# A change to a kernel

A Trainium2 kernel in raw Bass. Each change is traced through the code before it is run; then its result is given, and at the end why.

## The inputs

From the reference program:

~~~python
kernel_name = 'mk_metaformer_d1_conv_nhwc256_r4_55d271'
~~~

The reference program's inputs, by name, type and shape:

~~~text
x: float32 [1, 16, 128, 64]
L0_conv_ln_g: float32 [64]
L0_conv_ln_b: float32 [64]
L0_conv_Wq: float32 [64, 128]
L0_conv_Wkv: float32 [64, 256]
L0_conv_Wg: float32 [64, 128]
L0_conv_bg: float32 [128]
L0_conv_Wo: float32 [128, 64]
L0_conv_bo: float32 [64]
L0_ffn_Wr: float32 [64, 8]
L0_ffn_br: float32 [8]
L0_ffn_W1: float32 [8, 64, 128]
L0_ffn_b1: float32 [8, 128]
L0_ffn_W2: float32 [8, 128, 64]
L0_ffn_b2: float32 [8, 64]
L0_ffn_gamma: float32 [64]
L0_ffn_beta: float32 [64]
~~~

## The kernel

This version passes the check below. Parts that the changes do not touch are left out, as marked.

~~~python
from contextlib import ExitStack
import concourse.bass as bass
from concourse import mybir
F32 = mybir.dt.float32
F16 = mybir.dt.float16
U32 = mybir.dt.uint32
ALU = mybir.AluOpType
ACT = mybir.ActivationFunctionType
AX = mybir.AxisListType.X
ROWS, TOK, DIM = 16, 128, 64
HEADS, HD = 8, 16
INNER = HEADS * HD
EXPERTS, HID = 8, 128
TOKENS = ROWS * TOK
CHUNK = 4
CHUNKS = ROWS // CHUNK
EPS_OUTER, EPS_LN = 1e-6, 1e-5
CAPACITY = float(-(-TOKENS * 5 // (4 * EXPERTS)))
WSCALE = 64.0
SLOT, STACK = HD, 4 * HD
SHIFT = 3 * HD
QK = HEADS * STACK
K_AT = QK + SLOT
VCOLS = 32
AHEAD = 4
UNROLL = 4
def metaformer_kernel(nc, x, ln_g, ln_b, Wq, Wkv, Wg, bg, Wo, bo, Wr, br, W1, b1, W2, b2, gamma, beta, out):
# ... lines 28 to 30 left out
    with ctx:
        def sb(name, shape, dt=F32):
            return ctx.enter_context(nc.sbuf_tensor(name, shape, dt))
        def sem(name):
            return ctx.enter_context(nc.semaphore(name))
        x_all = sb("x_all", [TOK, ROWS, DIM])
# ... lines 37 to 44 left out
        lng_b = sb("lng_b", [TOK, DIM])
        lnb_b = sb("lnb_b", [TOK, DIM])
        bo_b = sb("bo_b", [TOK, DIM])
# ... lines 48 to 50 left out
        ident = sb("ident", [128, 128])
        ident16 = sb("ident16", [128, 128], F16)
        ones = sb("ones", [128, 128])
        neg_half = sb("neg_half", [TOK, ROWS])
        w_hi = sb("w_hi", [2 * DIM, 4 * INNER], F16)
        w_lo = sb("w_lo", [2 * DIM, 4 * INNER], F16)
        w1_split = sb("w1_split", [2 * DIM, 2, EXPERTS, HID], F16)
        stats = sb("stats", [TOK, CHUNK, 6])
        mv = sb("mv", [TOK, ROWS, 2])
        rstd = sb("rstd", [TOK, ROWS])
        xn = sb("xn", [TOK, ROWS, DIM])
        x_bo = sb("x_bo", [TOK, ROWS, DIM])
# ... lines 63 to 65 left out
        stack = sb("stack", [TOK, 4, 2 * (K_AT + 2 * SLOT)], F16)
        qk_t = sb("qk_t", [128, 2, 2, 4, TOK], F16)
        q2_t = sb("q2_t", [128, 2, 4, TOK], F16)
        v_aug = sb("v_aug", [TOK, 4, HEADS, VCOLS])
        gate = sb("gate", [TOK, 4, INNER])
        th = sb("th", [TOK, 4, INNER])
        prob = sb("prob", [TOK, 2, 2, 4, TOK])
        u_sb = sb("u_sb", [128, 2, 2, TOK])
        rden = sb("rden", [TOK, 4, HEADS])
        og1 = sb("og1", [TOK, 4, INNER])
        og = sb("og", [TOK, 4, INNER])
        og_t = sb("og_t", [INNER, 2, TOK])
        t_all = sb("t_all", [TOK, ROWS, DIM])
        mv2 = sb("mv2", [TOK, ROWS, 2])
        rstd2 = sb("rstd2", [TOK, ROWS])
        tn = sb("tn", [TOK, ROWS, DIM])
# ... lines 82 to 102 left out
        zb = sb("zb", [TOK, ROWS, DIM])
        res = sb("res", [TOK, ROWS, DIM])
        bank = [ctx.enter_context(nc.psum_tensor(f"bank{i}", [128, 512], F32)) for i in range(8)]
        B_PROJ, B_TQ, B_S1, B_S2, B_U, B_OUT = 0, 1, 2, 4, 6, 7
        proj_p = bank[B_PROJ][:, :]
        ogt_p = bank[B_PROJ][:, 0:TOK]
        tq_p = bank[B_TQ][:, :].bitcast(F16).rearrange("c (a p t) -> c a p t", a=2, p=4)
        s1_p = [bank[B_S1 + a][:, :].rearrange("q (p k) -> q p k", p=4) for a in range(2)]
        s2_p = [bank[B_S2 + a][:, :].rearrange("k (p q) -> k p q", p=4) for a in range(2)]
        u_p = bank[B_U][:, 0:2 * TOK].rearrange("c (a q) -> c a q", a=2)
        ut_p = bank[B_OUT][:, 0:2 * TOK].rearrange("q (h c) -> q h c", h=HEADS)
        y_p = bank[B_OUT][:, 2 * TOK:2 * TOK + DIM]
        ld = {n: sem(f"loaded_{n}") for n in ("x0", "x1", "x2", "x3", "w", "lng", "lnb", "bo", "bg", "wo",
                                              "w1", "w2", "b1", "b2", "wr", "br", "gamma", "beta")}
        pool_order = sem("pool_order")
        dve_order = sem("dve_order")
        consts = sem("consts")
# ... lines 120 to 123 left out
        mv_ok = sem("mv_ok")
        rstd_ok = sem("rstd_ok")
        xn_ok = sem("xn_ok")
        dve_norm = sem("dve_norm")
# ... lines 128 to 132 left out
        x_t_ok = sem("x_t_ok")
        x_bo_ok = sem("x_bo_ok")
# ... lines 135 to 137 left out
        split_ok = sem("split_ok")
        gate_ok = sem("gate_ok")
        tqk_done = sem("tqk_done")
        tqk_copied = sem("tqk_copied")
        s1_done = [sem("s1a_done"), sem("s1b_done")]
        max_done = sem("max_done")
        tq2_done = sem("tq2_done")
        tq2_copied = sem("tq2_copied")
        s2_done = [sem("s2a_done"), sem("s2b_done")]
        exp_done = sem("exp_done")
        tanh_done = sem("tanh_done")
        pv_done = sem("pv_done")
        u_copied = sem("u_copied")
        ut_done = sem("ut_done")
        ut_read = sem("ut_read")
        og_ok = sem("og_ok")
        ogt_done = sem("ogt_done")
        ogt_copied = sem("ogt_copied")
        wo_done = sem("wo_done")
        t_ok = sem("t_ok")
        mv2_ok = sem("mv2_ok")
        rstd2_ok = sem("rstd2_ok")
        tn_ok = sem("tn_ok")
# ... lines 161 to 187 left out
        res_ok = sem("res_ok")
        stored = sem("stored")
        block = ctx.enter_context(nc.Block())
        def on(stage, t):
            return not isinstance(t, int) or 0 <= t - stage < ROWS
        def steps(engine, step, before=None, after=None):
            for t in range(AHEAD):
                step(t, t)
                if before is not None:
                    before(t)
            if LOOP:
                with engine.Fori(AHEAD, ROWS, UNROLL) as t:
                    for k in range(UNROLL):
                        step(t + k, k)
            else:
                for t in range(AHEAD, ROWS):
                    step(t, t % 4)
            for t in range(ROWS, ROWS + AHEAD):
                if after is not None:
                    after(t - ROWS)
                step(t, t % 4)
        def stack_slots(b, q_slot, k_slot):
            first = q_slot * SLOT
            apart = K_AT + (k_slot - q_slot) * SLOT
            v = stack[:, b, first:first + 2 * apart].rearrange("t (a c) -> t a c", a=2)
            return v[:, :, 0:QK].rearrange("t a (h c) -> t a h c", c=STACK)[:, :, :, 0:SLOT]
        def pair(b, which, p):
            first = which * K_AT + 2 * STACK * p
            return stack[:, b, first:first + 2 * STACK]
        @block.sync
        def _(sp):
            for c in range(CHUNKS):
                sp.dma_start(x_all[:, c * CHUNK:(c + 1) * CHUNK, :],
                             x_d[:, c * CHUNK:(c + 1) * CHUNK, :]).then_inc(ld[f"x{c}"], 16)
                if c == 0:
                    for half in range(2):
                        rows = slice(half * DIM, (half + 1) * DIM)
                        sp.dma_start(w_in[rows, 0:INNER], Wq).then_inc(ld["w"], 16)
                        sp.dma_start(w_in[rows, INNER:2 * INNER], Wkv[:, 0:INNER]).then_inc(ld["w"], 16)
                        sp.dma_start(w_in[rows, 2 * INNER:3 * INNER], Wg).then_inc(ld["w"], 16)
                        sp.dma_start(w_in[rows, 3 * INNER:4 * INNER], Wkv[:, INNER:2 * INNER]).then_inc(ld["w"], 16)
            for half in range(2):
                rows = slice(half * DIM, (half + 1) * DIM)
                sp.dma_start(w1_in[rows, :, :], W1.rearrange("e d f -> d e f")).then_inc(ld["w1"], 16)
                sp.dma_start(b2_t[rows, :], b2).then_inc(ld["b2"], 16)
            sp.dma_start(wo[:, :], Wo).then_inc(ld["wo"], 16)
            sp.dma_start(w2_in[:, :, :], W2.rearrange("e f d -> f e d")).then_inc(ld["w2"], 16)
            sp.dma_start(b1_t[:, :], b1).then_inc(ld["b1"], 16)
            sp.dma_start(wr[:, :], Wr).then_inc(ld["wr"], 16)
            sp.dma_start(br_row[0:1, :], br.rearrange("(a e) -> a e", a=1)).then_inc(ld["br"], 16)
            for c in range(2):
                sp.wait_ge(res_ok, c + 1)
                sp.dma_start(out_d[:, 8 * c:8 * c + 8, :], res[:, 8 * c:8 * c + 8, :]).then_inc(stored, 16)
            sp.wait_ge(stored, 32)
        @block.scalar
        def _(act):
            def bcast(v):
                return v.rearrange("(a d) -> a d", a=1).broadcast_to([TOK, v.shape[0]])
            for name, dst, src in (("lng", lng_b, ln_g), ("lnb", lnb_b, ln_b), ("bo", bo_b, bo),
                                   ("bg", bg_b, bg), ("gamma", gamma_b, gamma), ("beta", beta_b, beta)):
                act.dma_start(dst[:, :], bcast(src)).then_inc(ld[name], 16)
            def high_x(c):
                r = slice(c * CHUNK, (c + 1) * CHUNK)
                act.wait_ge(xn_ok, c + 1)
                nc.scalar.activation(x_split[:, r, 0, :], xn[:, r, :], ACT.Copy).then_inc(x_hi_ok, 1)
            def copy_x_t(c):
                act.wait_ge(x_tp, c + 1)
                nc.scalar.activation(x_t[:, c * CHUNK:(c + 1) * CHUNK, :],
                                     bank[B_U][:, 0:256].bitcast(F16).rearrange("c (s t) -> c s t", s=CHUNK),
                                     ACT.Copy).then_inc(x_t_ok, 1)
            def step(t, k):
                if on(4, t):
                    s, b = t - 4, k % 2
                    act.wait_ge(ogt_done, s + 1)
                    if on(6, t):
                        act.wait_ge(wo_done, s - 1)
                    nc.scalar.activation(og_t[:, b, :], ogt_p, ACT.Copy).then_inc(ogt_copied, 1)
                if on(3, t):
                    s, b = t - 3, (k - 3) % 2
                    act.wait_ge(pv_done, s + 1)
                    if on(5, t):
                        act.wait_ge(ut_done, s - 1)
                    nc.scalar.activation(u_sb[:, b], u_p, ACT.Copy).then_inc(u_copied, 1)
                if on(0, t):
                    s, b = t, k
                    act.wait_ge(proj_done, s + 1)
                    if on(4, t):
                        act.wait_ge(split_ok, s - 3)
                        act.wait_ge(gate_ok, s - 3)
                        act.wait_ge(tq2_done, s - 3)
                        act.wait_ge(pv_done, s - 3)
                    qk = proj_p[:, 0:2 * INNER].rearrange("t (a h c) -> t a h c", a=2, h=HEADS)
                    nc.scalar.activation(stack_slots(b, 0, 0), qk, ACT.Copy, scale=1 / WSCALE)
                    nc.scalar.activation(qkg[:, b, :], proj_p[:, 0:3 * INNER], ACT.Copy,
                                         scale=1 / WSCALE).then_inc(qkg_ok, 1)
                    nc.scalar.activation(stack_slots(b, 1, 2), qk, ACT.Copy, scale=1 / WSCALE)
                    nc.scalar.activation(v_aug[:, b, :, 0:HD],
                                         proj_p[:, 3 * INNER:4 * INNER].rearrange("t (h c) -> t h c", h=HEADS),
                                         ACT.Copy, scale=1 / WSCALE).then_inc(proj_copied, 1)
                if on(1, t):
                    s, b = t - 1, (k - 1) % 4
                    act.wait_ge(gate_ok, s + 1)
                    if on(5, t):
                        act.wait_ge(ut_read, s - 3)
                    nc.scalar.activation(th[:, b, :], gate[:, b, :], ACT.Tanh, scale=0.5).then_inc(tanh_done, 1)
                if on(2, t):
                    s, b = t - 2, (k - 2) % 2
                    for a in range(2):
                        act.wait_ge(s2_done[a], s + 1)
                        if on(4, t):
                            act.wait_ge(pv_done, s - 1)
                        nc.scalar.activation(prob[:, b, a], s2_p[a], ACT.Exp, scale=HD ** -0.5).then_inc(exp_done, 1)
            def before(c):
                if c + 1 < CHUNKS:
                    high_x(c + 1)
                    copy_x_t(c + 1)
                else:
                    act.wait_ge(ld["w1"], 32)
                    nc.scalar.activation(w1_split[:, 0], w1_in[:, :, :], ACT.Copy, scale=WSCALE).then_inc(w1_hi_ok, 1)
            def high_t(c):
                r = slice(c * CHUNK, (c + 1) * CHUNK)
                act.wait_ge(tn_ok, c + 1)
                nc.scalar.activation(tn_split[:, r, 0, :], tn[:, r, :], ACT.Copy).then_inc(tn_hi_ok, 1)
            high_x(0)
            act.wait_ge(ld["w"], 8 * 16)
            nc.scalar.activation(w_hi[:, :], w_in[:, :], ACT.Copy, scale=WSCALE).then_inc(w_hi_ok, 1)
            copy_x_t(0)
            steps(act, step, before=before, after=lambda c: high_t(c) if c + 1 < CHUNKS else None)
            high_t(CHUNKS - 1)
            for c in range(CHUNKS):
                act.wait_ge(tn_tp, c + 1)
                nc.scalar.activation(tn_t[:, c * CHUNK:(c + 1) * CHUNK, :],
                                     bank[B_S1 + c][:, 0:256].bitcast(F16).rearrange("c (s t) -> c s t", s=CHUNK),
                                     ACT.Copy).then_inc(tn_t_ok, 1)
            for n, (src, dst, width) in enumerate(((0, 1, EXPERTS), (4, 5, EXPERTS), (8, 9, 2))):
                act.wait_ge(r_max, n + 1)
                nc.scalar.activation(rt[0:1, dst, 0:width], rt[0:1, src, 0:width], ACT.Exp,
                                     bias=rt[0:1, 12, n:n + 1], accum_out=rt[0:1, 13, n:n + 1]).then_inc(r_exp, 1)
# ... lines 326 to 342 left out
        def _(dve):
            order = [0]
            def then_next(instruction):
                order[0] += 1
                instruction.then_inc(dve_order, 1)
                dve.wait_ge(dve_order, order[0])
            nc.vector.memset(ones[:, :], 1.0).then_inc(consts, 1)
            nc.vector.memset(neg_half[:, :], -0.5).then_inc(consts, 1)
            def norm(c, src, mv_, rstd_, dst, read_ok, mv_sem, rstd_sem, dst_sem):
                read_ok(c)
                for i in range(CHUNK):
                    last = nc.vector.bn_stats(stats[:, i, :], src[:, c * CHUNK + i, :])
                then_next(last)
                for i in range(CHUNK):
                    last = nc.vector.bn_aggr(mv_[:, c * CHUNK + i, :], stats[:, i, :])
                last.then_inc(mv_sem, 1)
                dve.wait_ge(rstd_sem, c + 1)
                for i in range(CHUNK):
                    s = c * CHUNK + i
                    last = nc.vector.tensor_scalar(dst[:, s, :], src[:, s, :], mv_[:, s, 0:1], rstd_[:, s:s + 1],
                                                   ALU.subtract, ALU.mult)
                last.then_inc(dst_sem, 1)
            def norm_x(c):
                r = slice(c * CHUNK, (c + 1) * CHUNK)
                wide = [TOK, CHUNK, DIM]
                norm(c, x_all, mv, rstd, xn, lambda c: dve.wait_ge(ld[f"x{c}"], 16), mv_ok, rstd_ok, dve_norm)
                dve.wait_ge(dve_norm, c + 1)
                dve.wait_ge(ld["lng"], 16)
                then_next(nc.vector.tensor_tensor(xn[:, r, :], xn[:, r, :], lng_b[:, :].unsqueeze(1).broadcast_to(wide), ALU.mult))
                dve.wait_ge(ld["lnb"], 16)
                nc.vector.tensor_tensor(xn[:, r, :], xn[:, r, :], lnb_b[:, :].unsqueeze(1).broadcast_to(wide),
                                        ALU.add).then_inc(xn_ok, 1)
                dve.wait_ge(x_hi_ok, c + 1)
                nc.vector.tensor_tensor(x_split[:, r, 1, :], xn[:, r, :], x_split[:, r, 0, :], ALU.subtract).then_inc(x_split_ok, 1)
            def norm_t(c):
                norm(c, t_all, mv2, rstd2, tn, lambda c: dve.wait_ge(t_ok, (c + 1) * CHUNK), mv2_ok, rstd2_ok, tn_ok)
            norm_x(0)
            dve.wait_ge(w_hi_ok, 1)
            nc.vector.scalar_tensor_tensor(out=w_lo[:, :], in0=w_in[:, :], scalar=WSCALE, in1=w_hi[:, :],
                                           op0=ALU.mult, op1=ALU.subtract).then_inc(w_lo_ok, 1)
            dve.wait_ge(buffers_ok, 1)
            def step(t, k):
                if on(2, t):
                    s, b = t - 2, (k - 2) % 2
                    dve.wait_ge(tq2_done, s + 1)
                    if on(4, t):
                        dve.wait_ge(s2_done[1], s - 1)
                    nc.vector.tensor_copy(q2_t[:, b], tq_p[:, 0]).then_inc(tq2_copied, 1)
                if on(3, t):
                    s, b = t - 3, (k - 3) % 4
                    dve.wait_ge(ut_done, s + 1)
                    dve.wait_ge(tanh_done, s + 1)
                    if on(7, t):
                        dve.wait_ge(og_ok, s - 3)
                    nc.vector.reciprocal(rden[:, b, :], ut_p[:, :, HD])
                    nc.vector.scalar_tensor_tensor(out=og1[:, b, :].rearrange("t (h c) -> t h c", h=HEADS),
                                                   in0=th[:, b, :].rearrange("t (h c) -> t h c", h=HEADS), scalar=1.0,
                                                   in1=ut_p[:, :, 0:HD], op0=ALU.add, op1=ALU.mult).then_inc(ut_read, 1)
                if on(1, t):
                    s, b = t - 1, (k - 1) % 2
                    dve.wait_ge(tqk_done, s + 1)
                    if on(3, t):
                        dve.wait_ge(s2_done[1], s - 1)
                    nc.vector.tensor_copy(qk_t[:, b], tq_p).then_inc(tqk_copied, 1)
                if on(4, t):
                    s = t - 4
                    dve.wait_ge(wo_done, s + 1)
                    if isinstance(t, int):
                        dve.wait_ge(x_bo_ok, s // CHUNK + 1)
                        nc.vector.tensor_tensor(t_all[:, s, :], y_p, x_bo[:, s, :], ALU.add).then_inc(t_ok, 1)
                    else:
                        nc.vector.tensor_tensor(t_all[:, bass.ds(s, 1), :].rearrange("t s d -> t (s d)"), y_p,
                                                x_bo[:, bass.ds(s, 1), :].rearrange("t s d -> t (s d)"),
                                                ALU.add).then_inc(t_ok, 1)
                if on(1, t):
                    s, b = t - 1, (k - 1) % 4
                    for a in range(2):
                        dve.wait_ge(s1_done[a], s + 1)
                        q = stack[:, b, 0:QK].rearrange("t (p a c) -> t p a c", p=4, a=2)
                        nc.vector.tensor_reduce(q[:, :, a, SHIFT], s1_p[a], AX, ALU.max, negate=True).then_inc(max_done, 1)
                if on(0, t):
                    s, b = t, k
                    dve.wait_ge(qkg_ok, s + 1)
                    nc.vector.tensor_tensor(stack_slots(b, 2, 1),
                                            qkg[:, b, 0:2 * INNER].rearrange("t (a h c) -> t a h c", a=2, h=HEADS),
                                            stack_slots(b, 0, 0), ALU.subtract).then_inc(split_ok, 1)
            def before(c):
                if c + 1 < CHUNKS:
                    norm_x(c + 1)
                else:
                    dve.wait_ge(x_bo_ok, CHUNKS)
                    dve.wait_ge(w1_hi_ok, 1)
                    nc.vector.scalar_tensor_tensor(out=w1_split[:, 1], in0=w1_in[:, :, :], scalar=WSCALE,
                                                   in1=w1_split[:, 0], op0=ALU.mult, op1=ALU.subtract).then_inc(w1_split_ok, 1)
            steps(dve, step, before=before,
                  after=lambda c: norm_t(c) if c + 1 < CHUNKS else None)
# ... lines 439 to 500 left out
        def _(pool):
            order = [0]
            def then_next(instruction):
                order[0] += 1
                instruction.then_inc(pool_order, 1)
                pool.wait_ge(pool_order, order[0])
            pool.wait_ge(consts, 2)
            nc.gpsimd.affine_select(out=ident[:, :], in_=ones[:, :], compare_op=ALU.is_equal, fill=0.0, base=0,
                                    pattern=[[-1, 128]], channel_multiplier=1).then_inc(ident_ok, 1)
            pool.wait_ge(ident_ok, 1)
            nc.gpsimd.tensor_copy(ident16[:, :], ident[:, :]).then_inc(ident_ok, 1)
            def power(c, mv_, rstd_, scale, eps, mv_sem, rstd_sem):
                r = slice(c * CHUNK, (c + 1) * CHUNK)
                pool.wait_ge(mv_sem, c + 1)
                then_next(nc.gpsimd.tensor_scalar(rstd_[:, r], mv_[:, r, 1], scale, eps, ALU.mult, ALU.add))
                nc.gpsimd.tensor_tensor(rstd_[:, r], rstd_[:, r], neg_half[:, r], ALU.pow).then_inc(rstd_sem, 1)
            def finish_x(c):
                r = slice(c * CHUNK, (c + 1) * CHUNK)
                power(c, mv, rstd, 1.0 + EPS_LN, EPS_LN * EPS_OUTER, mv_ok, rstd_ok)
                wide = [TOK, CHUNK, DIM]
                pool.wait_ge(ld["bo"], 16)
                nc.gpsimd.tensor_tensor(x_bo[:, r, :], x_all[:, r, :], bo_b[:, :].unsqueeze(1).broadcast_to(wide),
                                        ALU.add).then_inc(x_bo_ok, 1)
            def finish_t(c):
                r = slice(c * CHUNK, (c + 1) * CHUNK)
                power(c, mv2, rstd2, 1.0, EPS_LN, mv2_ok, rstd2_ok)
                pool.wait_ge(tn_ok, c + 1)
                pool.wait_ge(tn_hi_ok, c + 1)
                nc.gpsimd.tensor_tensor(tn_split[:, r, 1, :], tn[:, r, :], tn_split[:, r, 0, :], ALU.subtract).then_inc(tn_split_ok, 1)
            finish_x(0)
            nc.gpsimd.memset(stack[:, :, :], 0.0)
            then_next(nc.gpsimd.memset(v_aug[:, :, :, HD:VCOLS], 0.0))
            nc.gpsimd.memset(stack[:, :, K_AT:K_AT + QK].rearrange("t b (h c) -> t b h c", c=STACK)[:, :, :, SHIFT], 1.0)
            then_next(nc.gpsimd.memset(v_aug[:, :, :, HD], 2.0))
            pool.sem_inc(buffers_ok, 1)
            pool.wait_ge(ld["bg"], 16)
            def step(t, k):
                if on(0, t):
                    s, b = t, k
                    pool.wait_ge(qkg_ok, s + 1)
                    if on(4, t):
                        pool.wait_ge(tanh_done, s - 3)
                    nc.gpsimd.tensor_tensor(gate[:, b, :], qkg[:, b, 2 * INNER:3 * INNER], bg_b[:, :],
                                            ALU.add).then_inc(gate_ok, 1)
                if on(3, t):
                    s, b = t - 3, (k - 3) % 4
                    pool.wait_ge(ut_read, s + 1)
                    if on(7, t):
                        pool.wait_ge(ogt_done, s - 3)
                    nc.gpsimd.tensor_tensor(og[:, b, :].rearrange("t (h c) -> t h c", h=HEADS),
                                            og1[:, b, :].rearrange("t (h c) -> t h c", h=HEADS),
                                            rden[:, b, :].unsqueeze(2).broadcast_to([TOK, HEADS, HD]),
                                            ALU.mult).then_inc(og_ok, 1)
            def before(c):
                if c + 1 < CHUNKS:
                    finish_x(c + 1)
            steps(pool, step, before=before, after=lambda c: finish_t(c) if c + 1 < CHUNKS else None)
            finish_t(CHUNKS - 1)
            for c in range(2):
                r = slice(8 * c, 8 * c + 8)
                pool.wait_ge(zvar_ok, c + 1)
                then_next(nc.gpsimd.tensor_scalar(zr[:, r], zvar[:, r], 1.0 / DIM, EPS_LN, ALU.mult, ALU.add))
                nc.gpsimd.tensor_tensor(zr[:, r], zr[:, r], neg_half[:, r], ALU.pow).then_inc(zr_ok, 1)
                pool.wait_ge(zn_ok, c + 1)
                wide = [TOK, 8, DIM]
                pool.wait_ge(ld["gamma"], 16)
                then_next(nc.gpsimd.tensor_tensor(zg[:, r, :], zn[:, r, :], gamma_b[:, :].unsqueeze(1).broadcast_to(wide), ALU.mult))
                pool.wait_ge(ld["beta"], 16)
# ... lines 569 to 571 left out
        def _(pe):
            pe.wait_ge(ident_ok, 2)
            def transpose_x(c):
                pe.wait_ge(x_split_ok, c + 1)
                if c > 0:
                    pe.wait_ge(x_t_ok, c)
                dst = bank[B_U][:, 0:256].bitcast(F16)
                for i in range(CHUNK):
                    last = nc.tensor.transpose(dst[:, i * TOK:(i + 1) * TOK],
                                               x_split[:, c * CHUNK + i].rearrange("t l d -> t (l d)"), ident16[:, :])
                last.then_inc(x_tp, 1)
            def step(t, k):
                if on(3, t):
                    s, b, b2_ = t - 3, (k - 3) % 4, (k - 3) % 2
                    pe.wait_ge(exp_done, 2 * s + 2)
                    pe.wait_ge(proj_copied, s + 1)
                    if on(4, t):
                        pe.wait_ge(u_copied, s)
                    else:
                        pe.wait_ge(x_t_ok, CHUNKS)
                    for a in range(2):
                        for p in range(4):
                            last = nc.tensor.matmul(u_p[32 * p:32 * p + 32, a, :], v_aug[:, b, 2 * p + a, :],
                                                    prob[:, b2_, a, p, :], start=True, stop=True)
                    last.then_inc(pv_done, 1)
                if on(0, t):
                    s = t
                    if isinstance(t, int):
                        pe.wait_ge(x_t_ok, s // CHUNK + 1)
                        lhs = x_t[:, s, :]
                    else:
# ... lines 603 to 606 left out
                        pe.wait_ge(ogt_copied, s - 3)
                    nc.tensor.matmul(proj_p, lhs, w_hi[:, :], start=True, stop=False)
                    nc.tensor.matmul(proj_p, lhs, w_lo[:, :], start=False, stop=True).then_inc(proj_done, 1)
                if on(2, t):
                    s, b = t - 2, (k - 2) % 4
                    pe.wait_ge(max_done, 2 * s + 2)
                    pe.wait_ge(tqk_copied, s + 1)
                    for p in range(4):
                        last = nc.tensor.transpose(tq_p[:, 0, p, :], pair(b, 0, p), ident16[:, :])
                    last.then_inc(tq2_done, 1)
                if on(3, t):
                    s, b = t - 3, (k - 3) % 2
                    pe.wait_ge(u_copied, s + 1)
                    if on(5, t):
                        pe.wait_ge(t_ok, s - 1)
                    for a in range(2):
                        last = nc.tensor.transpose(ut_p.rearrange("q (p a) c -> q p a c", a=2)[:, :, a, :],
                                                   u_sb[:, b, a, :], ident[:, :])
                    last.then_inc(ut_done, 1)
                if on(2, t):
                    s, b = t - 2, (k - 2) % 2
                    pe.wait_ge(tq2_copied, s + 1)
                    if on(3, t):
                        pe.wait_ge(exp_done, 2 * s)
                    for p in range(4):
                        for a in range(2):
                            r = slice(64 * a, 64 * a + STACK)
                            last = nc.tensor.matmul(s2_p[a][:, p, :], qk_t[r, b, 1, p, :], q2_t[r, b, p, :],
                                                    start=True, stop=True)
                            if p == 3:
                                last.then_inc(s2_done[a], 1)
                if on(1, t):
                    s, b = t - 1, (k - 1) % 4
                    pe.wait_ge(split_ok, s + 1)
                    pe.wait_ge(proj_copied, s + 1)
                    if on(2, t):
                        pe.wait_ge(tq2_copied, s)
                    for which in range(2):
                        for p in range(4):
                            last = nc.tensor.transpose(tq_p[:, which, p, :], pair(b, which, p), ident16[:, :])
                    last.then_inc(tqk_done, 1)
                if on(4, t):
                    s, b = t - 4, k % 2
                    pe.wait_ge(ogt_copied, s + 1)
                    if on(3, t):
                        pe.wait_ge(ut_read, t - 2)
                    else:
                        pe.wait_ge(t_ok, s)
                    nc.tensor.matmul(y_p, og_t[:, b, :], wo[:, :], start=True, stop=True).then_inc(wo_done, 1)
                if on(1, t):
                    s, b = t - 1, (k - 1) % 2
                    pe.wait_ge(tqk_copied, s + 1)
                    if on(2, t):
                        pe.wait_ge(max_done, 2 * s)
                    for p in range(4):
                        for a in range(2):
                            r = slice(64 * a, 64 * a + SHIFT)
                            last = nc.tensor.matmul(s1_p[a][:, p, :], qk_t[r, b, 0, p, :], qk_t[r, b, 1, p, :],
                                                    start=True, stop=True)
                            if p == 3:
                                last.then_inc(s1_done[a], 1)
                if on(3, t):
                    s, b = t - 3, (k - 3) % 4
                    pe.wait_ge(og_ok, s + 1)
                    if on(0, t):
                        pe.wait_ge(proj_copied, t + 1)
                    else:
                        pe.wait_ge(ogt_copied, s)
                    nc.tensor.transpose(ogt_p, og[:, b, :], ident[:, :]).then_inc(ogt_done, 1)
            transpose_x(0)
            pe.wait_ge(w_hi_ok, 1)
# ... lines 678 to 680 left out
            def before(c):
                if c + 1 < CHUNKS:
                    transpose_x(c + 1)
# ... lines 684 to 737 left out
LOOP = False
_ORDER = ["x", "L0_conv_ln_g", "L0_conv_ln_b", "L0_conv_Wq", "L0_conv_Wkv", "L0_conv_Wg", "L0_conv_bg", "L0_conv_Wo",
          "L0_conv_bo", "L0_ffn_Wr", "L0_ffn_br", "L0_ffn_W1", "L0_ffn_b1", "L0_ffn_W2", "L0_ffn_b2", "L0_ffn_gamma",
          "L0_ffn_beta"]
_COLUMNS = ("L0_ffn_b1", "L0_ffn_b2")
def kernel(**inputs):
# ... lines 744 to 749 left out
    for name in _ORDER:
# ... lines 751 to 755 left out
        args.append(nc.dram_tensor(f"in_{name}", a.shape, _mybir.dt.from_np(a.dtype), kind="ExternalInput").ap())
    args.append(nc.dram_tensor("out_0", (1, ROWS, TOK, DIM), _mybir.dt.float32, kind="ExternalOutput").ap())
# ... lines 758 to 760 left out
~~~

## The check

Each version is built for the chip and then run in the instruction-level simulator with its race detector on. The run must end, and the outputs must be finite and agree with the reference within bounds. A version can fail by a data race, a semaphore race, a deadlock, NaN or inf, wrong values, a read of memory that it has not written, or a refusal by the build. The simulator fills memory that was never written with NaN and refuses most reads of bytes that still belong to an earlier tile.

## Change 1, to the kernel above

~~~diff
--- before.py
+++ after.py
@@ -51,11 +51,13 @@
         ident = sb("ident", [128, 128])
         ident16 = sb("ident16", [128, 128], F16)
         ones = sb("ones", [128, 128])
+        table_warm = sb("table_warm", [TOK, 1])
         neg_half = sb("neg_half", [TOK, ROWS])
         w_hi = sb("w_hi", [2 * DIM, 4 * INNER], F16)
         w_lo = sb("w_lo", [2 * DIM, 4 * INNER], F16)
         w1_split = sb("w1_split", [2 * DIM, 2, EXPERTS, HID], F16)
-        stats = sb("stats", [TOK, CHUNK, 6])
+        stats = sb("stats", [TOK, ROWS, 6])
+        stats2 = sb("stats2", [TOK, ROWS, 6])
         mv = sb("mv", [TOK, ROWS, 2])
         rstd = sb("rstd", [TOK, ROWS])
         xn = sb("xn", [TOK, ROWS, DIM])
@@ -103,15 +105,16 @@
         zb = sb("zb", [TOK, ROWS, DIM])
         res = sb("res", [TOK, ROWS, DIM])
         bank = [ctx.enter_context(nc.psum_tensor(f"bank{i}", [128, 512], F32)) for i in range(8)]
-        B_PROJ, B_TQ, B_S1, B_S2, B_U, B_OUT = 0, 1, 2, 4, 6, 7
+        B_PROJ, B_TQK, B_S1, B_S2, B_U, B_UT = 0, 1, 2, 4, 6, 7
         proj_p = bank[B_PROJ][:, :]
         ogt_p = bank[B_PROJ][:, 0:TOK]
-        tq_p = bank[B_TQ][:, :].bitcast(F16).rearrange("c (a p t) -> c a p t", a=2, p=4)
+        tqk_p = bank[B_TQK][:, :].bitcast(F16).rearrange("c (a p t) -> c a p t", a=2, p=4)
+        tq2_p = bank[B_UT][:, 256:512].bitcast(F16).rearrange("c (p t) -> c p t", p=4)
         s1_p = [bank[B_S1 + a][:, :].rearrange("q (p k) -> q p k", p=4) for a in range(2)]
         s2_p = [bank[B_S2 + a][:, :].rearrange("k (p q) -> k p q", p=4) for a in range(2)]
         u_p = bank[B_U][:, 0:2 * TOK].rearrange("c (a q) -> c a q", a=2)
-        ut_p = bank[B_OUT][:, 0:2 * TOK].rearrange("q (h c) -> q h c", h=HEADS)
-        y_p = bank[B_OUT][:, 2 * TOK:2 * TOK + DIM]
+        ut_p = bank[B_UT][:, 0:2 * TOK].rearrange("q (h c) -> q h c", h=HEADS)
+        y_p = bank[B_U][:, 2 * TOK:2 * TOK + DIM]
         ld = {n: sem(f"loaded_{n}") for n in ("x0", "x1", "x2", "x3", "w", "lng", "lnb", "bo", "bg", "wo",
                                               "w1", "w2", "b1", "b2", "wr", "br", "gamma", "beta")}
         pool_order = sem("pool_order")
@@ -188,6 +191,7 @@
         res_ok = sem("res_ok")
         stored = sem("stored")
         block = ctx.enter_context(nc.Block())
+        WIDE = [TOK, CHUNK, DIM]
         def on(stage, t):
             return not isinstance(t, int) or 0 <= t - stage < ROWS
         def steps(engine, step, before=None, after=None):
@@ -241,6 +245,8 @@
             sp.wait_ge(stored, 32)
         @block.scalar
         def _(act):
+            act.wait_ge(consts, 2)
+            nc.scalar.activation(table_warm[:, :], neg_half[:, 0:1], ACT.Exp)
             def bcast(v):
                 return v.rearrange("(a d) -> a d", a=1).broadcast_to([TOK, v.shape[0]])
             for name, dst, src in (("lng", lng_b, ln_g), ("lnb", lnb_b, ln_b), ("bo", bo_b, bo),
@@ -298,8 +304,9 @@
                             act.wait_ge(pv_done, s - 1)
                         nc.scalar.activation(prob[:, b, a], s2_p[a], ACT.Exp, scale=HD ** -0.5).then_inc(exp_done, 1)
             def before(c):
+                if c + 2 < CHUNKS:
+                    high_x(c + 2)
                 if c + 1 < CHUNKS:
-                    high_x(c + 1)
                     copy_x_t(c + 1)
                 else:
                     act.wait_ge(ld["w1"], 32)
@@ -312,6 +319,7 @@
             act.wait_ge(ld["w"], 8 * 16)
             nc.scalar.activation(w_hi[:, :], w_in[:, :], ACT.Copy, scale=WSCALE).then_inc(w_hi_ok, 1)
             copy_x_t(0)
+            high_x(1)
             steps(act, step, before=before, after=lambda c: high_t(c) if c + 1 < CHUNKS else None)
             high_t(CHUNKS - 1)
             for c in range(CHUNKS):
@@ -348,72 +356,60 @@
                 dve.wait_ge(dve_order, order[0])
             nc.vector.memset(ones[:, :], 1.0).then_inc(consts, 1)
             nc.vector.memset(neg_half[:, :], -0.5).then_inc(consts, 1)
-            def norm(c, src, mv_, rstd_, dst, read_ok, mv_sem, rstd_sem, dst_sem):
-                read_ok(c)
+            def moments(c, src, stats, mv_, mv_sem):
                 for i in range(CHUNK):
-                    last = nc.vector.bn_stats(stats[:, i, :], src[:, c * CHUNK + i, :])
+                    last = nc.vector.bn_stats(stats[:, c * CHUNK + i, :], src[:, c * CHUNK + i, :])
                 then_next(last)
                 for i in range(CHUNK):
-                    last = nc.vector.bn_aggr(mv_[:, c * CHUNK + i, :], stats[:, i, :])
+                    last = nc.vector.bn_aggr(mv_[:, c * CHUNK + i, :], stats[:, c * CHUNK + i, :])
                 last.then_inc(mv_sem, 1)
+            def normed(c, src, mv_, rstd_, dst, rstd_sem):
+                r = slice(c * CHUNK, (c + 1) * CHUNK)
+                then_next(nc.vector.tensor_tensor(dst[:, r, :], src[:, r, :], mv_[:, r, 0:1].broadcast_to(WIDE), ALU.subtract))
                 dve.wait_ge(rstd_sem, c + 1)
-                for i in range(CHUNK):
-                    s = c * CHUNK + i
-                    last = nc.vector.tensor_scalar(dst[:, s, :], src[:, s, :], mv_[:, s, 0:1], rstd_[:, s:s + 1],
-                                                   ALU.subtract, ALU.mult)
-                last.then_inc(dst_sem, 1)
-            def norm_x(c):
+                return nc.vector.tensor_tensor(dst[:, r, :], dst[:, r, :], rstd_[:, r].unsqueeze(2).broadcast_to(WIDE), ALU.mult)
+            def low_x(c):
                 r = slice(c * CHUNK, (c + 1) * CHUNK)
-                wide = [TOK, CHUNK, DIM]
-                norm(c, x_all, mv, rstd, xn, lambda c: dve.wait_ge(ld[f"x{c}"], 16), mv_ok, rstd_ok, dve_norm)
-                dve.wait_ge(dve_norm, c + 1)
-                dve.wait_ge(ld["lng"], 16)
-                then_next(nc.vector.tensor_tensor(xn[:, r, :], xn[:, r, :], lng_b[:, :].unsqueeze(1).broadcast_to(wide), ALU.mult))
-                dve.wait_ge(ld["lnb"], 16)
-                nc.vector.tensor_tensor(xn[:, r, :], xn[:, r, :], lnb_b[:, :].unsqueeze(1).broadcast_to(wide),
-                                        ALU.add).then_inc(xn_ok, 1)
                 dve.wait_ge(x_hi_ok, c + 1)
                 nc.vector.tensor_tensor(x_split[:, r, 1, :], xn[:, r, :], x_split[:, r, 0, :], ALU.subtract).then_inc(x_split_ok, 1)
             def norm_t(c):
-                norm(c, t_all, mv2, rstd2, tn, lambda c: dve.wait_ge(t_ok, (c + 1) * CHUNK), mv2_ok, rstd2_ok, tn_ok)
-            norm_x(0)
+                dve.wait_ge(t_ok, (c + 1) * CHUNK)
+                moments(c, t_all, stats2, mv2, mv2_ok)
+                normed(c, t_all, mv2, rstd2, tn, rstd2_ok).then_inc(tn_ok, 1)
+            for c in range(CHUNKS):
+                dve.wait_ge(ld[f"x{c}"], 16)
+                moments(c, x_all, stats, mv, mv_ok)
+            for c in range(CHUNKS):
+                last = normed(c, x_all, mv, rstd, xn, rstd_ok)
+                if c == 0:
+                    then_next(last)
+                    r = slice(0, CHUNK)
+                    dve.wait_ge(ld["lng"], 16)
+                    then_next(nc.vector.tensor_tensor(xn[:, r, :], xn[:, r, :], lng_b[:, :].unsqueeze(1).broadcast_to(WIDE), ALU.mult))
+                    dve.wait_ge(ld["lnb"], 16)
+                    nc.vector.tensor_tensor(xn[:, r, :], xn[:, r, :], lnb_b[:, :].unsqueeze(1).broadcast_to(WIDE),
+                                            ALU.add).then_inc(xn_ok, 1)
+                else:
+                    last.then_inc(dve_norm, 1)
+                if c == 1:
+                    low_x(0)
             dve.wait_ge(w_hi_ok, 1)
             nc.vector.scalar_tensor_tensor(out=w_lo[:, :], in0=w_in[:, :], scalar=WSCALE, in1=w_hi[:, :],
                                            op0=ALU.mult, op1=ALU.subtract).then_inc(w_lo_ok, 1)
             dve.wait_ge(buffers_ok, 1)
             def step(t, k):
+                if on(1, t):
+                    s, b = t - 1, (k - 1) % 2
+                    dve.wait_ge(tqk_done, s + 1)
+                    if on(3, t):
+                        dve.wait_ge(s2_done[1], s - 1)
+                    nc.vector.tensor_copy(qk_t[:, b], tqk_p).then_inc(tqk_copied, 1)
                 if on(2, t):
                     s, b = t - 2, (k - 2) % 2
                     dve.wait_ge(tq2_done, s + 1)
                     if on(4, t):
                         dve.wait_ge(s2_done[1], s - 1)
-                    nc.vector.tensor_copy(q2_t[:, b], tq_p[:, 0]).then_inc(tq2_copied, 1)
-                if on(3, t):
-                    s, b = t - 3, (k - 3) % 4
-                    dve.wait_ge(ut_done, s + 1)
-                    dve.wait_ge(tanh_done, s + 1)
-                    if on(7, t):
-                        dve.wait_ge(og_ok, s - 3)
-                    nc.vector.reciprocal(rden[:, b, :], ut_p[:, :, HD])
-                    nc.vector.scalar_tensor_tensor(out=og1[:, b, :].rearrange("t (h c) -> t h c", h=HEADS),
-                                                   in0=th[:, b, :].rearrange("t (h c) -> t h c", h=HEADS), scalar=1.0,
-                                                   in1=ut_p[:, :, 0:HD], op0=ALU.add, op1=ALU.mult).then_inc(ut_read, 1)
-                if on(1, t):
-                    s, b = t - 1, (k - 1) % 2
-                    dve.wait_ge(tqk_done, s + 1)
-                    if on(3, t):
-                        dve.wait_ge(s2_done[1], s - 1)
-                    nc.vector.tensor_copy(qk_t[:, b], tq_p).then_inc(tqk_copied, 1)
-                if on(4, t):
-                    s = t - 4
-                    dve.wait_ge(wo_done, s + 1)
-                    if isinstance(t, int):
-                        dve.wait_ge(x_bo_ok, s // CHUNK + 1)
-                        nc.vector.tensor_tensor(t_all[:, s, :], y_p, x_bo[:, s, :], ALU.add).then_inc(t_ok, 1)
-                    else:
-                        nc.vector.tensor_tensor(t_all[:, bass.ds(s, 1), :].rearrange("t s d -> t (s d)"), y_p,
-                                                x_bo[:, bass.ds(s, 1), :].rearrange("t s d -> t (s d)"),
-                                                ALU.add).then_inc(t_ok, 1)
+                    nc.vector.tensor_copy(q2_t[:, b], tq2_p).then_inc(tq2_copied, 1)
                 if on(1, t):
                     s, b = t - 1, (k - 1) % 4
                     for a in range(2):
@@ -426,9 +422,29 @@
                     nc.vector.tensor_tensor(stack_slots(b, 2, 1),
                                             qkg[:, b, 0:2 * INNER].rearrange("t (a h c) -> t a h c", a=2, h=HEADS),
                                             stack_slots(b, 0, 0), ALU.subtract).then_inc(split_ok, 1)
+                if on(3, t):
+                    s, b = t - 3, (k - 3) % 4
+                    dve.wait_ge(ut_done, s + 1)
+                    dve.wait_ge(tanh_done, s + 1)
+                    if on(7, t):
+                        dve.wait_ge(og_ok, s - 3)
+                    nc.vector.reciprocal(rden[:, b, :], ut_p[:, :, HD])
+                    nc.vector.scalar_tensor_tensor(out=og1[:, b, :].rearrange("t (h c) -> t h c", h=HEADS),
+                                                   in0=th[:, b, :].rearrange("t (h c) -> t h c", h=HEADS), scalar=1.0,
+                                                   in1=ut_p[:, :, 0:HD], op0=ALU.add, op1=ALU.mult).then_inc(ut_read, 1)
+                if on(4, t):
+                    s = t - 4
+                    dve.wait_ge(wo_done, s + 1)
+                    if isinstance(t, int):
+                        dve.wait_ge(x_bo_ok, s // CHUNK + 1)
+                        nc.vector.tensor_tensor(t_all[:, s, :], y_p, x_bo[:, s, :], ALU.add).then_inc(t_ok, 1)
+                    else:
+                        nc.vector.tensor_tensor(t_all[:, bass.ds(s, 1), :].rearrange("t s d -> t (s d)"), y_p,
+                                                x_bo[:, bass.ds(s, 1), :].rearrange("t s d -> t (s d)"),
+                                                ALU.add).then_inc(t_ok, 1)
             def before(c):
                 if c + 1 < CHUNKS:
-                    norm_x(c + 1)
+                    low_x(c + 1)
                 else:
                     dve.wait_ge(x_bo_ok, CHUNKS)
                     dve.wait_ge(w1_hi_ok, 1)
@@ -514,12 +530,20 @@
                 pool.wait_ge(mv_sem, c + 1)
                 then_next(nc.gpsimd.tensor_scalar(rstd_[:, r], mv_[:, r, 1], scale, eps, ALU.mult, ALU.add))
                 nc.gpsimd.tensor_tensor(rstd_[:, r], rstd_[:, r], neg_half[:, r], ALU.pow).then_inc(rstd_sem, 1)
-            def finish_x(c):
+            def power_x(c):
+                power(c, mv, rstd, 1.0 + EPS_LN, EPS_LN * EPS_OUTER, mv_ok, rstd_ok)
+            def weight_x(c):
                 r = slice(c * CHUNK, (c + 1) * CHUNK)
-                power(c, mv, rstd, 1.0 + EPS_LN, EPS_LN * EPS_OUTER, mv_ok, rstd_ok)
-                wide = [TOK, CHUNK, DIM]
+                pool.wait_ge(dve_norm, c)
+                pool.wait_ge(ld["lng"], 16)
+                then_next(nc.gpsimd.tensor_tensor(xn[:, r, :], xn[:, r, :], lng_b[:, :].unsqueeze(1).broadcast_to(WIDE), ALU.mult))
+                pool.wait_ge(ld["lnb"], 16)
+                nc.gpsimd.tensor_tensor(xn[:, r, :], xn[:, r, :], lnb_b[:, :].unsqueeze(1).broadcast_to(WIDE),
+                                        ALU.add).then_inc(xn_ok, 1)
+            def add_bo(c):
+                r = slice(c * CHUNK, (c + 1) * CHUNK)
                 pool.wait_ge(ld["bo"], 16)
-                nc.gpsimd.tensor_tensor(x_bo[:, r, :], x_all[:, r, :], bo_b[:, :].unsqueeze(1).broadcast_to(wide),
+                nc.gpsimd.tensor_tensor(x_bo[:, r, :], x_all[:, r, :], bo_b[:, :].unsqueeze(1).broadcast_to(WIDE),
                                         ALU.add).then_inc(x_bo_ok, 1)
             def finish_t(c):
                 r = slice(c * CHUNK, (c + 1) * CHUNK)
@@ -527,12 +551,17 @@
                 pool.wait_ge(tn_ok, c + 1)
                 pool.wait_ge(tn_hi_ok, c + 1)
                 nc.gpsimd.tensor_tensor(tn_split[:, r, 1, :], tn[:, r, :], tn_split[:, r, 0, :], ALU.subtract).then_inc(tn_split_ok, 1)
-            finish_x(0)
-            nc.gpsimd.memset(stack[:, :, :], 0.0)
+            for first in (0, K_AT):
+                v = stack[:, :, first:first + QK].rearrange("t b (h c) -> t b h c", c=STACK)
+                nc.gpsimd.memset(v[:, :, :, SHIFT:STACK], 0.0)
             then_next(nc.gpsimd.memset(v_aug[:, :, :, HD:VCOLS], 0.0))
-            nc.gpsimd.memset(stack[:, :, K_AT:K_AT + QK].rearrange("t b (h c) -> t b h c", c=STACK)[:, :, :, SHIFT], 1.0)
+            nc.gpsimd.memset(v[:, :, :, SHIFT], 1.0)
             then_next(nc.gpsimd.memset(v_aug[:, :, :, HD], 2.0))
             pool.sem_inc(buffers_ok, 1)
+            for c in range(CHUNKS):
+                power_x(c)
+                if c > 0:
+                    weight_x(c)
             pool.wait_ge(ld["bg"], 16)
             def step(t, k):
                 if on(0, t):
@@ -551,10 +580,7 @@
                                             og1[:, b, :].rearrange("t (h c) -> t h c", h=HEADS),
                                             rden[:, b, :].unsqueeze(2).broadcast_to([TOK, HEADS, HD]),
                                             ALU.mult).then_inc(og_ok, 1)
-            def before(c):
-                if c + 1 < CHUNKS:
-                    finish_x(c + 1)
-            steps(pool, step, before=before, after=lambda c: finish_t(c) if c + 1 < CHUNKS else None)
+            steps(pool, step, before=add_bo, after=lambda c: finish_t(c) if c + 1 < CHUNKS else None)
             finish_t(CHUNKS - 1)
             for c in range(2):
                 r = slice(8 * c, 8 * c + 8)
@@ -581,19 +607,24 @@
                                                x_split[:, c * CHUNK + i].rearrange("t l d -> t (l d)"), ident16[:, :])
                 last.then_inc(x_tp, 1)
             def step(t, k):
-                if on(3, t):
-                    s, b, b2_ = t - 3, (k - 3) % 4, (k - 3) % 2
-                    pe.wait_ge(exp_done, 2 * s + 2)
+                if on(1, t):
+                    s, b = t - 1, (k - 1) % 4
+                    pe.wait_ge(split_ok, s + 1)
                     pe.wait_ge(proj_copied, s + 1)
+                    if on(2, t):
+                        pe.wait_ge(tqk_copied, s)
+                    for which in range(2):
+                        for p in range(4):
+                            last = nc.tensor.transpose(tqk_p[:, which, p, :], pair(b, which, p), ident16[:, :])
+                    last.then_inc(tqk_done, 1)
+                if on(2, t):
+                    s, b = t - 2, (k - 2) % 4
+                    pe.wait_ge(max_done, 2 * s + 2)
                     if on(4, t):
-                        pe.wait_ge(u_copied, s)
-                    else:
-                        pe.wait_ge(x_t_ok, CHUNKS)
-                    for a in range(2):
-                        for p in range(4):
-                            last = nc.tensor.matmul(u_p[32 * p:32 * p + 32, a, :], v_aug[:, b, 2 * p + a, :],
-                                                    prob[:, b2_, a, p, :], start=True, stop=True)
-                    last.then_inc(pv_done, 1)
+                        pe.wait_ge(ut_read, s - 1)
+                    for p in range(4):
+                        last = nc.tensor.transpose(tq2_p[:, p, :], pair(b, 0, p), ident16[:, :])
+                    last.then_inc(tq2_done, 1)
                 if on(0, t):
                     s = t
                     if isinstance(t, int):
@@ -607,22 +638,18 @@
                         pe.wait_ge(ogt_copied, s - 3)
                     nc.tensor.matmul(proj_p, lhs, w_hi[:, :], start=True, stop=False)
                     nc.tensor.matmul(proj_p, lhs, w_lo[:, :], start=False, stop=True).then_inc(proj_done, 1)
-                if on(2, t):
-                    s, b = t - 2, (k - 2) % 4
-                    pe.wait_ge(max_done, 2 * s + 2)
+                if on(1, t):
+                    s, b = t - 1, (k - 1) % 2
                     pe.wait_ge(tqk_copied, s + 1)
+                    if on(2, t):
+                        pe.wait_ge(max_done, 2 * s)
                     for p in range(4):
-                        last = nc.tensor.transpose(tq_p[:, 0, p, :], pair(b, 0, p), ident16[:, :])
-                    last.then_inc(tq2_done, 1)
-                if on(3, t):
-                    s, b = t - 3, (k - 3) % 2
-                    pe.wait_ge(u_copied, s + 1)
-                    if on(5, t):
-                        pe.wait_ge(t_ok, s - 1)
-                    for a in range(2):
-                        last = nc.tensor.transpose(ut_p.rearrange("q (p a) c -> q p a c", a=2)[:, :, a, :],
-                                                   u_sb[:, b, a, :], ident[:, :])
-                    last.then_inc(ut_done, 1)
+                        for a in range(2):
+                            r = slice(64 * a, 64 * a + SHIFT)
+                            last = nc.tensor.matmul(s1_p[a][:, p, :], qk_t[r, b, 0, p, :], qk_t[r, b, 1, p, :],
+                                                    start=True, stop=True)
+                            if p == 3:
+                                last.then_inc(s1_done[a], 1)
                 if on(2, t):
                     s, b = t - 2, (k - 2) % 2
                     pe.wait_ge(tq2_copied, s + 1)
@@ -635,36 +662,37 @@
                                                     start=True, stop=True)
                             if p == 3:
                                 last.then_inc(s2_done[a], 1)
-                if on(1, t):
-                    s, b = t - 1, (k - 1) % 4
-                    pe.wait_ge(split_ok, s + 1)
+                if on(3, t):
+                    s, b, b2_ = t - 3, (k - 3) % 4, (k - 3) % 2
+                    pe.wait_ge(exp_done, 2 * s + 2)
                     pe.wait_ge(proj_copied, s + 1)
-                    if on(2, t):
-                        pe.wait_ge(tq2_copied, s)
-                    for which in range(2):
+                    if on(4, t):
+                        pe.wait_ge(u_copied, s)
+                        if on(5, t):
+                            pe.wait_ge(t_ok, s - 1)
+                    else:
+                        pe.wait_ge(x_t_ok, CHUNKS)
+                    for a in range(2):
                         for p in range(4):
-                            last = nc.tensor.transpose(tq_p[:, which, p, :], pair(b, which, p), ident16[:, :])
-                    last.then_inc(tqk_done, 1)
+                            last = nc.tensor.matmul(u_p[32 * p:32 * p + 32, a, :], v_aug[:, b, 2 * p + a, :],
+                                                    prob[:, b2_, a, p, :], start=True, stop=True)
+                    last.then_inc(pv_done, 1)
+                if on(3, t):
+                    s, b = t - 3, (k - 3) % 2
+                    pe.wait_ge(u_copied, s + 1)
+                    pe.wait_ge(tq2_copied, t - 1 if on(2, t) else ROWS)
+                    for a in range(2):
+                        last = nc.tensor.transpose(ut_p.rearrange("q (p a) c -> q p a c", a=2)[:, :, a, :],
+                                                   u_sb[:, b, a, :], ident[:, :])
+                    last.then_inc(ut_done, 1)
                 if on(4, t):
                     s, b = t - 4, k % 2
                     pe.wait_ge(ogt_copied, s + 1)
                     if on(3, t):
-                        pe.wait_ge(ut_read, t - 2)
+                        pe.wait_ge(u_copied, t - 2)
                     else:
                         pe.wait_ge(t_ok, s)
                     nc.tensor.matmul(y_p, og_t[:, b, :], wo[:, :], start=True, stop=True).then_inc(wo_done, 1)
-                if on(1, t):
-                    s, b = t - 1, (k - 1) % 2
-                    pe.wait_ge(tqk_copied, s + 1)
-                    if on(2, t):
-                        pe.wait_ge(max_done, 2 * s)
-                    for p in range(4):
-                        for a in range(2):
-                            r = slice(64 * a, 64 * a + SHIFT)
-                            last = nc.tensor.matmul(s1_p[a][:, p, :], qk_t[r, b, 0, p, :], qk_t[r, b, 1, p, :],
-                                                    start=True, stop=True)
-                            if p == 3:
-                                last.then_inc(s1_done[a], 1)
                 if on(3, t):
                     s, b = t - 3, (k - 3) % 4
                     pe.wait_ge(og_ok, s + 1)
~~~

### Trace

1. The hunks, in order.
 - Allocations: new `table_warm [128,1]`; `stats` grows to 16 rows, and `stats2` is new. That adds under 1 KiB per partition.
 - PSUM: `tqk_p` keeps bank 1. `tq2_p` takes bank 7 fp32 columns 256:512. `y_p` moves to bank 6 columns 256:320.
 - ACT: waits `consts` 2 and runs a warm Exp; `high_x` runs one chunk earlier.
 - DVE: `norm` splits into `moments` and `normed`, `low_x` is new, and the step is reordered.
 - Pool: partial stack memsets, `power_x`, `weight_x`, `add_bo`.
 - PE: the step is reordered, with new waits for banks 6 and 7.

2. Warm Exp. It reads `neg_half[:, 0:1]`. The two DVE memsets each increment `consts`, so `act.wait_ge(consts, 2)` covers the write. Nothing reads `table_warm`. DVE's memsets precede all its waits, so ACT's DMAs are only delayed.

3. Stack memset. Is any column now read unwritten? `K_AT` is 528 and the row is 1120 wide. `pair` reads 0:512 and 528:1040. The projections write slots (0,0), (1,2) and (2,1), so slots 0, 1, 2 of each 64-column head get data on both sides. The memsets cover columns 48:64 of each head on both sides. After the loop `v` is the K side, so 1.0 goes to K column 48. Every column read is written. ACT's slots and columns 48:64 are disjoint, and PE reads after `split_ok`, which DVE raises only after `buffers_ok`.

4. Start-up order. Pool runs power 0, power 1, weight 1, power 2, and so on. `weight_x(1)` needs `dve_norm` 1, from `normed(1)`, which needs `rstd_ok` 2, already posted by power 1. `low_x(0)` needs `x_hi_ok` 1, which comes from ACT after `xn_ok` 1. ACT's `high_x(1)` precedes the steps; `low_x(1)` at `before(0)` needs `x_hi_ok` 2, so it is met. `copy_x_t(3)` falls at `before(2)`, ahead of PE's `x_t_ok` 4 at t=3. No cycle.

5. `xn_ok` has two producers: DVE posts 1, Pool posts 2 to 4. Could Pool's come first? Pool waits `dve_norm` 1, set by `normed(1)`, which is behind the DVE add that posts `xn_ok` and behind a `then_next`. Pool's increment follows DVE's.

6. Bank 6. At step t, `pv` (s=t-3) waits `u_copied` s and, from t=5, `t_ok` s-1=t-4, so y of t-5, the last one written, has been read. At t=5 that is `t_ok` 1. `y` then waits `u_copied` t-2, so ACT has copied u of t-3 before the write. At t=19 it waits `t_ok` 15. ACT's u read and DVE's y read are therefore kept apart.

7. Bank 7. `tq2` (s=t-2) waits `ut_read` s-1=t-3, so ut of t-4 has been read; at t=4 this is 1. `ut` waits `tq2_copied` t-1, hence DVE's copy of s=t-2 is over; at t=18 it waits 16. PE itself waited for the previous `tq2_copied` before s2. Bank 1 has only `tqk`, guarded by `tqk_copied` s. All these matmuls are single start/stop groups or transposes, so clearing a bank's bits harms no open sum.

8. Steady-state cycle, t=8. PE: tqk(7) needs `split_ok` 8 from DVE step 7. tq2(6) needs `max_done` 14 and `ut_read` 5, both DVE step 7. Then proj(8); s1(7) needs DVE's first copy, s2(6) its second copy, and pv(5) needs exp(5) from ACT step 7. ACT copies u(5), then proj(8), which releases DVE's split(8). DVE then reaches ut(5), Pool makes og, and PE's last transpose follows. Each wait leads to earlier work.

9. `moments`/`normed` on x. Does the subtract see `mv`? `bn_aggr` writes `mv_` and only increments `mv_sem`; DVE does not wait on it. For chunks 0 to 2, the next `moments` has a `then_next` on a later `bn_stats`. For chunk 3, the `then_next` calls in `normed(0..2)` intervene before `normed(3)` reads. `normed(0)` begins with chunk 0, which is three such waits back. The x side is covered, given in-order completion on that queue, which the bn_stats chain already uses. Shapes: `mv_[:, r, 0:1]` is [128,4,1] broadcast to [128,4,64], a legal SBUF operand.

10. The same pair on t. `norm_t(c)` is `moments(c, t_all, stats2, mv2, mv2_ok)` immediately followed by `normed(...)`. The instructions run: four `bn_stats`, `then_next` wait, four `bn_aggr` into `mv2[:, 4c..4c+3, :]`, the last with `then_inc(mv2_ok)`. The next DVE instruction is `tensor_tensor(dst, src, mv_[:, r, 0:1].broadcast_to(WIDE), ALU.subtract)`, reading those four means. Is there a wait between? `dve.wait_ge(rstd_sem, c + 1)` stands after the subtract. In the removed `norm`, that wait stood before the read of `mv_`, and since Pool raises `rstd2_ok` only after waiting `mv2_ok`, it had also ordered the means. It no longer does so.

11. Does the queue itself order them? The Trainium skill's Vector page states that the pipeline drain does not make a same-engine read-after-write safe: a small statistic used by the following op can be read stale without a semaphore or an intervening op. The row i=3 write has no op between it and the subtract. The kernel's own habits agree: `then_next` between `bn_stats` and `bn_aggr`, and the removed `dve.wait_ge(dve_norm, c + 1)` on DVE's own increment. For c=0 the accesses meet at `mv2[:, 0:4, 0]`, in `after(0)`, and again in later chunks. No other line orders that pair.

12. The remaining places. `add_bo` reads `x_all` after all `power_x` calls have waited `mv_ok` 4, which follows DVE's load waits; it runs for c=0..3, giving `x_bo_ok` 4. `low_x` reads Pool's `xn` through `xn_ok` then `x_hi_ok`. The left-out PE tail and router lines may use banks; no claim is made on them.

13. Weighing. The bank moves and start-up reorder hold. The one fault is the unordered DVE write of `mv2` by `bn_aggr` and its read by the subtract in `norm_t`, present on every run. The forecast is a data race report on `mv2`; the doubt is whether the detector treats adjacent same-engine accesses as ordered.

Verdict before the run: it fails with a data race (chance of passing: 8 in 100).

### Result

The version failed with a data race.

~~~text
RaceCondition: Single-core race (core 0)
READ(mv2) without proper synchronization with prior op WRITE(mv2) which is DVE instruction #168, but this READ is only synchronized with DVE instructions through #167.
Prior Instruction I-871 : DVE BNStatsAggregate wait:S[dve_order]>=11 out=[dt.float32@mv2_set:[[32, 128], [1, 2]]] in=[dt.float32@stats2_set:[[96, 128], [1, 6]]] 
Current Instruction I-875 : DVE TensorTensor out=[dt.float32@tn_set:[[1024, 128], [1, 256]]] in=[dt.float32@t_all_set:[[1024, 128], [1, 256]], dt.float32@mv2_set:[[32, 128], [2, 4], [0, 64]]] op=AluOpType.subtract  update:S[dve_order]++1
Prior Instruction Traceback:
  File 
~~~

## Trying a fix

Steps 10 and 11 found this. I-871, waiting for `dve_order` 11, is chunk 0's first `bn_aggr`, DVE #168; I-875 subtracts its `mv2` means, synchronized only through #167. A `mv2_ok` wait must separate `moments` and `normed`; the x side has later waits.

~~~diff
--- before.py
+++ after.py
@@ -376,4 +376,5 @@
                 dve.wait_ge(t_ok, (c + 1) * CHUNK)
                 moments(c, t_all, stats2, mv2, mv2_ok)
+                dve.wait_ge(mv2_ok, c + 1)
                 normed(c, t_all, mv2, rstd2, tn, rstd2_ok).then_inc(tn_ok, 1)
             for c in range(CHUNKS):
~~~

The last `bn_aggr` of chunk c raises `mv2_ok` to c + 1, and DVE now waits for that before the subtract, so all four means are complete. The producer precedes the wait in DVE's own queue and the next increment follows it, so neither a deadlock nor a semaphore race arises. No memory is added. The remaining doubt is a later fault in the left-out tail, where the moved banks may be reused; the printed waits leave that risk small. Chance of passing: 89 in 100.

The patched version passed the check.

The pass confirms the wait on `mv2_ok`; the patched version was not run on a chip. It cures the fault: DVE waits for its own last `bn_aggr` of the chunk before it reads the means. The subtract still stands ahead of the `rstd2_ok` wait, where the change put it. The forecast's doubt about the left-out tail was a guess, and no fault showed there.

## Why change 1 failed

The rule of the check is that a DVE instruction which reads what an earlier DVE instruction wrote needs, between them, a semaphore wait that covers the write or an explicit drain; a wait on a later DVE instruction covers it too, as on the x side. The Trainium skill's Vector page says that the drain does not make such a read safe, and that a small statistic read by the next op was measured stale on trn2. That case was a scalar operand; the page also measured a stale tensor read, of the tail of a tile that the previous op wrote, and found that one intervening DVE op removed the staleness. Here only the i=3 aggregate has no op between it and the subtract, whose pattern reaches that row last, so harm on a chip is possible but was not shown by a run.

The trace in hindsight. Steps 10 and 11 decided it. Step 11 singles out the row i=3, but the detector's pair begins with the first of the four aggregates, so distance of a few ops in the queue did not count as order.

The doubt in step 13, whether the detector orders adjacent same-engine accesses, is settled for DVE: it does not. Step 9's finding that the x side is covered holds: the patched version adds no wait there and passes. Steps 6 to 8, on banks and cycles, fit that pass. Step 12 made no claim on left-out lines.

To carry over. When a wait on another engine's result is moved past an instruction, check whether it also ordered that instruction against the same engine's own preceding write, as the `rstd_sem` wait did for the means in `mv2`.
